# A change to a kernel

A Trainium2 kernel in Tile. Each change is traced through the code before it is run; then its result is given, and at the end why.

## The inputs

The reference program's inputs, by name, type and shape:

~~~text
x: float32 [3125, 256]
src: int32 [103125]
dst: int32 [103125]
edge_attr_16: float32 [103125, 16]
edge_attr_4: float32 [103125, 4]
L0_gnn_Wp: float32 [256, 256]
L0_gnn_a_src: float32 [1, 8, 32]
L0_gnn_a_trg: float32 [1, 8, 32]
L0_gnn_Wskip: float32 [256, 256]
L0_gnn_bias: float32 [256]
L0_mix_Wqkv: float32 [256, 768]
L0_mix_Wproj: float32 [256, 256]
L0_mix_bproj: float32 [256]
L0_mix_ln_g: float32 [256]
L0_mix_ln_b: float32 [256]
L0_mix_Wg1: float32 [256, 64]
L0_mix_bg1: float32 [64]
L0_mix_Wg2: float32 [64, 256]
L0_mix_bg2: float32 [256]
L0_ffn_gamma: float32 [256]
L0_ffn_beta: float32 [256]
L0_ffn_Wr: float32 [256, 8]
L0_ffn_br: float32 [8]
L0_ffn_W1: float32 [8, 256, 512]
L0_ffn_b1: float32 [8, 512]
L0_ffn_W2: float32 [8, 512, 256]
L0_ffn_b2: float32 [8, 256]
L1_gnn_W1: float32 [4, 64, 256]
L1_gnn_a1: float32 [4, 128]
L1_gnn_W2: float32 [256, 256]
L1_gnn_a2: float32 [512]
L1_mix_Wq: float32 [256, 256]
L1_mix_Wk: float32 [256, 256]
L1_mix_Wv: float32 [256, 256]
L1_mix_Wm: float32 [256, 256]
L1_mix_W1: float32 [512, 512]
L1_mix_W2: float32 [512, 256]
L1_mix_g1: float32 [256]
L1_mix_b1: float32 [256]
L1_mix_g2: float32 [256]
L1_mix_b2: float32 [256]
L1_ffn_sW1: float32 [256, 256]
L1_ffn_sb1: float32 [256]
L1_ffn_sW2: float32 [256, 128]
L1_ffn_sb2: float32 [128]
L1_ffn_sW3: float32 [128, 256]
L1_ffn_sb3: float32 [256]
L1_ffn_eW1: float32 [4, 256, 128]
L1_ffn_eb1: float32 [4, 128]
L1_ffn_eW2: float32 [4, 128, 64]
L1_ffn_eb2: float32 [4, 64]
L1_ffn_eW3: float32 [4, 64, 256]
L1_ffn_eb3: float32 [4, 256]
L1_ffn_gW: float32 [256, 4]
L1_ffn_gb: float32 [4]
L2_gnn_W: float32 [256, 256]
L2_gnn_att_src: float32 [4, 64]
L2_gnn_att_dst: float32 [4, 64]
L2_gnn_bias: float32 [256]
L2_gnn_gamma: float32 [256]
L2_gnn_beta: float32 [256]
L2_mix_Wq: float32 [256, 256]
L2_mix_Wkv: float32 [512, 256]
L2_mix_Wproj: float32 [256, 256]
L2_mix_bproj: float32 [256]
L2_ffn_Wr: float32 [256, 8]
L2_ffn_br: float32 [8]
L2_ffn_W1: float32 [8, 256, 256]
L2_ffn_b1: float32 [8, 256]
L2_ffn_g1: float32 [8, 256]
L2_ffn_be1: float32 [8, 256]
L2_ffn_m1: float32 [8, 256]
L2_ffn_v1: float32 [8, 256]
L2_ffn_W2: float32 [8, 256, 256]
L2_ffn_b2: float32 [8, 256]
L2_ffn_g2: float32 [8, 256]
L2_ffn_be2: float32 [8, 256]
L2_ffn_m2: float32 [8, 256]
L2_ffn_v2: float32 [8, 256]
L2_ffn_Wo: float32 [8, 256, 256]
L2_ffn_bo: float32 [8, 256]
L3_gnn_W_n: float32 [256, 256]
L3_gnn_attn_l: float32 [8, 32, 4]
L3_gnn_attn_r: float32 [8, 32, 4]
L3_gnn_attn_m: float32 [8, 16, 4]
L3_mix_kln_weight: float32 [8, 1, 32]
L3_mix_kln_bias: float32 [8, 1, 32]
L3_mix_vln_weight: float32 [8, 1, 32]
L3_mix_vln_bias: float32 [8, 1, 32]
L3_ffn_W1: float32 [256, 1024]
L3_ffn_b1: float32 [1024]
L3_ffn_Wg: float32 [1024, 8]
L3_ffn_bg: float32 [8]
L3_ffn_Wd: float32 [8, 1024, 256]
L3_ffn_bd: float32 [8, 256]
~~~

## The kernel

This version passes the check below. Parts that the changes do not touch are left out, as marked.

~~~python
from contextlib import ExitStack
import numpy as np
import concourse.bacc as bacc
import concourse.bass as bass
import concourse.tile as tile
from concourse import mybir
from concourse.bass_utils import run_bass_kernel_spmd
F32 = mybir.dt.float32
BF16 = mybir.dt.bfloat16
I32 = mybir.dt.int32
I16 = mybir.dt.int16
U8 = mybir.dt.uint8
AF = mybir.ActivationFunctionType
OP = mybir.AluOpType
# ... lines 15 to 19 left out
TP = 125
NT = N // TP
C = 256
# ... lines 23 to 31 left out
NS = -(-N // P)
GN = 5
NG = N // GN
SEG = 256
# ... lines 36 to 52 left out
class Net:
    def __init__(self, ctx, tc, ins):
# ... lines 55 to 59 left out
        self.norms = ctx.enter_context(tc.tile_pool(name="norms", bufs=7))
# ... lines 61 to 67 left out
        self.above = c.tile([P, P], F32, name="above")
        nc.vector.tensor_scalar(self.above, d, 0.0, None, op0=OP.is_gt)
# ... lines 70 to 77 left out
    def sort_edges(self):
# ... lines 79 to 81 left out
        with ExitStack() as s:
# ... lines 83 to 134 left out
            for k in range(NCH):
# ... lines 136 to 179 left out
                for j in range(CH):
                    st = nc.gpsimd.indirect_dma_start(
                        out=self.rec, out_offset=bass.IndirectOffsetOnAxis(ap=pos[:, j:j + 1], axis=0),
                        in_=rec[:, j, :], in_offset=None)
                    tc.declare_no_dep(st.ins, group="rec", reason="each edge has a place of its own")
                    tc.add_to_no_dep_group("rec", st.ins)
# ... lines 186 to 189 left out
        self.same = c.tile([P, NE], F32, name="same")
# ... lines 191 to 254 left out
        for i, (t0, nt) in enumerate(groups):
# ... lines 256 to 286 left out
    def gnn_nodes(self, name, xT, H, EC):
# ... lines 288 to 293 left out
        with ExitStack() as s:
# ... lines 295 to 299 left out
            for t in range(NT):
# ... lines 301 to 311 left out
                st = nc.gpsimd.indirect_dma_start(
                    out=self.eterm, out_offset=bass.IndirectOffsetOnAxis(ap=self.first_i[:, t:t + 1], axis=0),
                    in_=ed[:, t, :], in_offset=None)
                tc.declare_no_dep(st.ins, group="e_" + name, reason="each node has a row of its own")
                tc.add_to_no_dep_group("e_" + name, st.ins)
# ... lines 317 to 329 left out
    def gnn_edges(self, name, H, EC, slope, masked=False):
# ... lines 331 to 339 left out
        with ExitStack() as s:
# ... lines 341 to 347 left out
            for k in range(NCH):
# ... lines 349 to 384 left out
                nc.scalar.activation(f, f, AF.Exp)
                nc.vector.tensor_sub(l, l, m[:, 1:, :])
                nc.scalar.activation(l, l, AF.Exp)
# ... lines 388 to 414 left out
            nc.scalar.activation(x, x, AF.Exp)
# ... lines 416 to 429 left out
    def gnn_gather(self, att, sums, carry, H, eps=None, loop_slope=None):
# ... lines 431 to 434 left out
        with ExitStack() as s:
# ... lines 436 to 441 left out
            for t0 in range(0, NT, G):
# ... lines 443 to 450 left out
                if loop_slope is not None:
# ... lines 452 to 461 left out
                    both.append(own)
# ... lines 463 to 466 left out
                for g in both:
                    nc.vector.tensor_sub(g[:, :, HW:], g[:, :, HW:], top)
                    nc.scalar.activation(g[:, :, HW:], g[:, :, HW:], AF.Exp)
                    v = g[:, :, :HW].rearrange("p t (h d) -> p t h d", h=H)
                    nc.vector.tensor_mul(v, v, g[:, :, HW:][:, :, :, None].to_broadcast([TP, G, H, D + 1]))
                    vs.append(v)
# ... lines 473 to 480 left out
            if eps is not None:
# ... lines 482 to 492 left out
                nc.scalar.activation(seen, seen, AF.Exp)
# ... lines 494 to 542 left out
    def moments(self, src, group):
        nc = self.nc
        t0, nt = group
        mv = self.norms.tile([TP, 4, 2], F32, name="mv")
        for t in range(nt):
            st = self.norms.tile([TP, nc.vector.BN_STATS_DIM], F32, name="bn_st")
            nc.vector.bn_stats(st, src[:, t0 + t, :])
            nc.vector.bn_aggr(mv[:, t, :], st)
        return mv
    def normed(self, out, src, group, mv):
        nc = self.nc
        t0, nt = group
        rstd = self.norms.tile([TP, 4], F32, name="rstd")
        nc.scalar.activation(rstd[:, :nt], mv[:, :nt, 1], AF.Sqrt, bias=self.eps5[:TP], scale=1.0)
        nc.vector.reciprocal(rstd[:, :nt], rstd[:, :nt])
        for t in range(nt):
            nc.vector.tensor_scalar(out[:, t0 + t, :], src[:, t0 + t, :], mv[:, t, 0:1], rstd[:, t:t + 1],
                                    op0=OP.subtract, op1=OP.mult)
    def layernorm_twice(self, out, src, group):
        nc = self.nc
        w = self.norms
        t0, nt = group
        mv = w.tile([TP, 4, 2], F32, name="mv")
        for t in range(nt):
            st = w.tile([TP, nc.vector.BN_STATS_DIM], F32, name="bn_st")
            nc.vector.bn_stats(st, src[:, t0 + t, :])
            nc.vector.bn_aggr(mv[:, t, :], st)
        rstd = w.tile([TP, 4], F32, name="rstd")
        nc.scalar.activation(rstd[:, :nt], mv[:, :nt, 1], AF.Sqrt, bias=self.eps10[:TP], scale=1.0 + 1e-5)
        nc.vector.reciprocal(rstd[:, :nt], rstd[:, :nt])
        for t in range(nt):
            nc.vector.tensor_scalar(out[:, t0 + t, :], src[:, t0 + t, :], mv[:, t, 0:1], rstd[:, t:t + 1],
# ... lines 575 to 586 left out
        at = pool.tile([TP, n], F32, name="at_" + tag)
# ... lines 588 to 590 left out
    def top2(self, pool, v):
# ... lines 592 to 599 left out
        nc.scalar.activation(w2, w2, AF.Exp)
# ... lines 601 to 610 left out
    def exponents(self, pool, v):
# ... lines 612 to 617 left out
        nc.scalar.activation(p, p, AF.Exp)
# ... lines 619 to 651 left out
    def elu_plus_1(self, pool, out, p, tag):
        nc = self.nc
        shape = list(out.shape)
        e = pool.tile(shape, F32, name="elu_e" + tag)
        nc.scalar.activation(e, p, AF.Exp)
        r = pool.tile(shape, F32, name="elu_r" + tag)
        nc.scalar.activation(r, p, AF.Relu)
        nc.vector.scalar_tensor_tensor(out, e, 1.0, r, op0=OP.min, op1=OP.add)
    def mix0(self, x, xn, xT):
        nc, tc = self.nc, self.tc
        with ExitStack() as s:
# ... lines 663 to 692 left out
            with tc.tile_pool(name="m0k", bufs=1) as kp:
# ... lines 694 to 703 left out
                for m in range(KC):
                    nc.scalar.activation(kT[:, m, :], kT[:, m, :], AF.Exp, bias=mx[:, m:m + 1], scale=1.0)
# ... lines 706 to 793 left out
    def keys_values(self, c, w, x, xn, xT, wkv, work, add=lambda i: None):
# ... lines 795 to 797 left out
        with tc.tile_pool(name="la1", bufs=1, space=PSUM) as ps1, tc.tile_pool(name="la4", bufs=3, space=PSUM) as ps, \
# ... lines 799 to 806 left out
            for t in range(NT):
# ... lines 808 to 824 left out
                if t > 1 and need <= min(done, NT):
                    need = next(work, 0)
# ... lines 827 to 846 left out
    def mix1(self, x, xn, xT, work=iter(()), results=None):
        nc, tc = self.nc, self.tc
        with ExitStack() as s:
# ... lines 850 to 881 left out
                    p = ps.tile([TP, 2, C], F32, name="p_t")
# ... lines 883 to 886 left out
            def network(t0, nt):
# ... lines 888 to 891 left out
                    p = ps.tile([P, 512], F32, name="p_t")
# ... lines 893 to 898 left out
                for f in range(4):
                    p = ps.tile([P, 512], F32, name="p_q")
                    self.mm(p[:, :n], [(w1[:, k, f * P:(f + 1) * P], both[k]) for k in range(4)])
                    nc.scalar.activation(h[:, f, :n], p[:, :n], AF.Relu)
                for t in range(0, nt, 2):
                    m = min(2, nt - t)
                    p = ps.tile([TP, 2, C], F32, name="p_t")
# ... lines 906 to 914 left out
            for i in range(len(GROUPS) + 1):
                if i < len(GROUPS):
                    message(*GROUPS[i])
                next(work, None)
                if i:
                    network(*GROUPS[i - 1])
                next(work, None)
    def elu(self, w, att, t0=0, nt=NT):
# ... lines 923 to 948 left out
    def ffn1(self, x, xn, xT, weights):
        nc, tc = self.nc, self.tc
        E = 4
        with ExitStack() as s:
# ... lines 953 to 977 left out
            for i, (t0, nt) in enumerate(GROUPS):
# ... lines 979 to 982 left out
                for m in range(KC):
                    p = ps.tile([P, 512], F32, name="p_tr")
                    self.mm(p[:, :n], [(s1[:, k, m * P:(m + 1) * P], xT[:, k, cs]) for k in range(KC)])
                    nc.scalar.activation(h1[:, m, :n], p[:, :n], AF.Relu, bias=sb1[:, m:m + 1], scale=1.0)
# ... lines 987 to 989 left out
                nc.scalar.activation(h2[:, :n], p[:, :n], AF.Relu, bias=sb2[:, 0:1], scale=1.0)
                wf = turned(i)
                pairs = []
                for j in range(E // 2):
                    hs = []
                    for e in (2 * j, 2 * j + 1):
                        p = ps.tile([P, 512], F32, name="p_tr")
                        self.mm(p[:, :n], [(e1[:, e, k, :], xT[:, k, cs]) for k in range(KC)])
                        hs.append(w.tile([P, 512], F32, name="h1e"))
                        nc.scalar.activation(hs[-1][:, :n], p[:, :n], AF.Relu, bias=eb1[:, e, :], scale=1.0)
# ... lines 1000 to 1005 left out
                    nc.scalar.activation(pair[:, :n], p[:, :n], AF.Relu, bias=eb2[:, j:j + 1], scale=1.0)
                    nc.vector.tensor_mul(pair[:, :n], pair[:, :n], g[:, :n])
                    pairs.append(pair)
# ... lines 1009 to 1015 left out
    def gnn2_out(self, x, xn, att, weights, t0=0, nt=NT):
        nc = self.nc
        for b in range(t0, t0 + nt, 2):
# ... lines 1019 to 1024 left out
            mv = self.moments(a, (0, n))
            yield
            self.normed(a, a, (0, n), mv)
# ... lines 1028 to 1033 left out
    def mix2(self, x, xn, xT, work=iter(())):
        nc, tc = self.nc, self.tc
        with ExitStack() as s:
# ... lines 1037 to 1048 left out
            for i in range(len(GROUPS) + 1):
                if i < len(GROUPS):
                    msgs[i] = self.queries(w, ps, xT, wq, kv, den, finish, *GROUPS[i])
                next(work, None)
# ... lines 1053 to 1056 left out
                        p = ps.tile([TP, 2, C], F32, name="p_t")
# ... lines 1058 to 1068 left out
        g, be, m, var, b = (v[:, i] for i in range(5))
# ... lines 1070 to 1090 left out
        t0, nt = GROUPS[0]
# ... lines 1092 to 1097 left out
    def ffn2(self, x, xn, xT, weights, tail=None, between=None):
        nc, tc = self.nc, self.tc
        E = 8
        with ExitStack() as s:
# ... lines 1102 to 1105 left out
            wfs, mid, hid, mv = {}, {}, {}, {}
# ... lines 1107 to 1112 left out
            def layer(i, e, l, h):
# ... lines 1114 to 1116 left out
                for m in range(KC):
                    p = ps.tile([P, 512], F32, name="p_tr")
                    self.mm(p[:, :n], [((w1, w2)[l][:, e, k, m * P:(m + 1) * P], h[k]) for k in range(KC)])
                    nc.scalar.activation(o[:, m, :n], p[:, :n], AF.Relu, bias=b[:, e, m:m + 1], scale=g[:, e, m:m + 1])
# ... lines 1121 to 1124 left out
            def second(i, e):
                hid[i, e] = layer(i, e, 1, mid.pop((i, e)))
            def third(i, e):
                t0, nt = GROUPS[i]
                h = hid.pop((i, e))
# ... lines 1130 to 1148 left out
            def aside(i, e):
                if i + 1 < len(GROUPS):
                    t0, nt = GROUPS[i + 1]
                    if e == 0:
                        mv[i] = self.moments(x, GROUPS[i + 1])
                    if e == 1:
                        self.normed(xn, x, GROUPS[i + 1], mv[i])
# ... lines 1156 to 1165 left out
                if tail and i == 0:
                    for _ in range(3):
                        next(tail, None)
# ... lines 1169 to 1192 left out
        for t0, nt in GROUPS:
# ... lines 1194 to 1239 left out
        for t0 in range(0, NT, 2):
# ... lines 1241 to 1297 left out
class Dense(Net):
    def prepare(self, pool, xT):
# ... lines 1300 to 1302 left out
        with ExitStack() as s:
# ... lines 1304 to 1314 left out
            at = w.tile([TP, GN], F32, name="at")
# ... lines 1316 to 1368 left out
            while group:
# ... lines 1370 to 1378 left out
            ends = w.tile([TP, 2, 16], F32, name="ends")
            for i, op in enumerate((OP.max, OP.min)):
                nc.vector.tensor_reduce(ends[:, i, :], p_ends.rearrange("p t e -> p e t"), AX.X, op)
            p = ps.tile([16, 2, TP], F32, name="p_e")
            both = w.tile([16, 2], F32, name="both_ends")
            for i, op in enumerate((OP.max, OP.min)):
                nc.tensor.transpose(p[:, i, :], ends[:, i, :], self.ident[:TP, :TP])
# ... lines 1386 to 1408 left out
    def begin(self, pool, x, xn, xT):
        nc, tc = self.nc, self.tc
        self.ctx_d = self.dram.tile([P, KC * (P + 1)], F32, name="ctx_d")
        with ExitStack() as s:
# ... lines 1413 to 1419 left out
            next(checks)
# ... lines 1421 to 1435 left out
            next(checks, None)
# ... lines 1437 to 1440 left out
    def context_tile(self, w, ps, p_ctx, xT, wkv, t):
# ... lines 1442 to 1447 left out
        nc.scalar.activation(ek, p[:, :C], AF.Exp)
# ... lines 1449 to 1490 left out
    def counts(self, pieces, later):
# ... lines 1492 to 1494 left out
        B = 10
        with ExitStack() as s:
# ... lines 1497 to 1504 left out
            for i in range(2):
                seg.append(w.tile([P, P, 2 * B], BF16, name="oh_lo").rearrange("p a b -> p (a b)").bitcast(F32)[:TP].rearrange("p (g s) -> p g s", s=SEG))
                self.part_dma(nc.scalar if i else nc.sync, seg[i], self.seg_d[i])
            for i, name in enumerate(("lo_t", "key_t")):
# ... lines 1509 to 1516 left out
                by_edge.append(t)
# ... lines 1518 to 1528 left out
            for step, g0 in enumerate(order):
# ... lines 1530 to 1562 left out
                while done < (step + 1) * PIECES0 // steps:
                    next(work, None)
# ... lines 1565 to 1625 left out
    def node_pieces(self, nodes, name, xT, H, slope, w, ps, logs=None):
# ... lines 1627 to 1631 left out
        es = w.tile([P, NS, H], F32, name="es")
        nc.gpsimd.memset(es[:, NS - 1, :], 0.0)
        nc.gpsimd.memset(zs[:, NS - 1, :], 0.0)
        nc.gpsimd.memset(zs[:, :, HW:], 0.0)
        yield GROUPS[0][1]
        at = 0
        for t0, nt in GROUPS:
            cs = slice(t0 * TP, (t0 + nt) * TP)
            p = ps.tile([P, 512], F32, name="p_a")[:H, :nt * TP]
            self.mm(p, [(gw[:, k, C + H:], xT[:, k, cs]) for k in range(KC)])
            q = w.tile([64, 512], F32, name="hg")[:H, :nt * TP]
            nc.scalar.activation(q, p, AF.Exp, scale=1.0 - slope)
            nc.sync.dma_start(q_d[:, cs], q)
            if logs:
                e = w.tile([P, KC, 512], F32, name="gate")[:H, 0, :nt * TP]
                nc.scalar.activation(e, p, AF.Copy)
                nc.sync.dma_start(logs[1][:, cs], e)
            yield t0 + nt
            while at < NS and min((at + 1) * P, N) <= (t0 + nt) * TP:
                t, at = at, at + 1
                n = min(P, N - t * P)
                p = ps.tile([P, 512], F32, name="p_a")[:, :C + H]
                self.mm(p[:n], [(xT[:, k, t * P:t * P + n], gw[:, k, :C + H]) for k in range(KC)])
                zh = zs[:n, t, :HW].rearrange("p (h d) -> p h d", h=H)
                nc.scalar.activation(zh[:, :, :D], p[:n, :C].rearrange("p (h d) -> p h d", h=H), AF.Copy)
                nc.vector.tensor_copy(es[:n, t, :], p[:n, C:])
                yield t0 + nt + (4 if at < NS and min((at + 1) * P, N) > (t0 + nt) * TP else 0)
        nc.scalar.activation(bar, es, AF.Exp, scale=slope - 1.0)
        if logs:
            nc.gpsimd.tensor_copy(logs[0][:, 0], es)
            nc.gpsimd.tensor_scalar(logs[0][:, 1], es, slope - 1.0, None, op0=OP.mult)
        nc.scalar.activation(es, es, AF.Exp)
        nc.vector.tensor_scalar(es, es, 2.0 ** -30, None, op0=OP.mult)
        yield
        for h in range(H):
            zh = zs[:, :, h * (D + 1):(h + 1) * (D + 1)]
            nc.vector.tensor_mul(zh[:, :, :D], zh[:, :, :D], es[:, :, h:h + 1].to_broadcast([P, NS, D]))
            nc.vector.tensor_copy(zh[:, :, D], es[:, :, h])
            if h % 2:
                yield
    def dense_nodes(self, c, name, xT, H, slope):
        nodes = self.nodes(c, name, H)
        with self.tc.tile_pool(name="dn", bufs=1) as w, self.tc.tile_pool(name="dnp", bufs=4, space=PSUM) as ps:
            for _ in self.node_pieces(nodes, name, xT, H, slope, w, ps):
                pass
        return nodes
    def beside(self, c, name, xT, H, slope, mix):
        nodes = self.nodes(c, name, H)
        with self.tc.tile_pool(name="dn", bufs=1) as w, self.tc.tile_pool(name="dnp", bufs=1, space=PSUM) as ps:
            work = self.node_pieces(nodes, name, xT, H, slope, w, ps)
            mix(work)
            for _ in work:
                pass
        return nodes
    def weigh(self, w, q, bar, a, n, K, width=875):
        pt = w.tile([P, width], F32, name="pt")
        self.nc.vector.scalar_tensor_tensor(pt[:K, :n], q, bar, a[:K, :n], op0=OP.max, op1=OP.mult)
        return pt
    def count_tile(self, w, t, d0, n, loops, width=875):
        nc = self.nc
        K = min(P, N - t * P)
        a = w.tile([P, width], U8, name="a")
        nc.sync.dma_start(a[:K, :n], self.count_d[t, :K, d0:d0 + n])
        if loops:
            lo, hi = max(t * P, d0), min(t * P + K, d0 + n)
            if lo < hi:
                nc.vector.tensor_add(a[:K, lo - d0:hi - d0], a[:K, lo - d0:hi - d0], self.ident[:K, lo - t * P:hi - t * P])
        return a, K
    def dense_pairs(self, att, nodes, then):
        nc, tc = self.nc, self.tc
        H, D = 8, 32
        W = D + 1
        zs, bar, q_d, log_s, log_d = nodes
        ENGINES = {mybir.EngineType.PE, mybir.EngineType.DVE, mybir.EngineType.Activation, mybir.EngineType.Pool, mybir.EngineType.SP}
        with ExitStack() as s:
            wq = s.enter_context(tc.tile_pool(name="daq", bufs=3))
            wa = s.enter_context(tc.tile_pool(name="daa", bufs=4))
            wp = s.enter_context(tc.tile_pool(name="dap", bufs=4))
            wo = s.enter_context(tc.tile_pool(name="dao", bufs=2))
            we = s.enter_context(tc.tile_pool(name="dae", bufs=2))
            ps_n = s.enter_context(tc.tile_pool(name="dapn", bufs=3, space=PSUM))
# ... lines 1713 to 1725 stand in the diff
            def products(accs, ps, name, t0, nt, h0, t, K, pts):
                for b, (a, k) in enumerate(split(nt)):
                    if t == 0:
                        accs.append(ps.tile([P, 512], F32, name=name))
                    for i in range(2):
                        z = (h0 + i) * W
                        nc.tensor.matmul(accs[b][64 * i:64 * i + 64, :k * TP], zs[:K, t, z:z + 64], pts[i][:K, a * TP:(a + k) * TP],
                                         start=(t == 0), stop=(t == NS - 1))
            def finish(accs, t0, nt, h0):
                os = []
                for acc, (a, k) in zip(accs, split(nt)):
# ... lines 1737 to 1742 stand in the diff
                            nc.tensor.transpose(p[:, j, :], o[:, j * TP:(j + 1) * TP], self.ident)
                        yield
                        v = p[:, :k].rearrange("p t (j d) -> p t j d", d=64)
                        inv = wo.tile([TP, 4, 2], F32, name="inv")[:, :k]
                        nc.vector.tensor_scalar(inv, v[:, :, :, D], 1e-30, None, op0=OP.max)
                        nc.vector.reciprocal(inv, inv)
# ... lines 1749 to 1757 stand in the diff
                nc.sync.dma_start(qs[u, i], dview(q_d, (h0 + i) * N + t0 * TP, [[0, P], [1, nt * TP]]))
            def near_counts(n):
                (t0, nt), _ = near[n // NS]
                counts[n] = self.count_tile(wa, n % NS, t0 * TP, nt * TP, False, 9 * TP)
            def near_weigh(n):
                u, t = divmod(n, NS)
                (_, nt), h0 = near[u]
                a, K = counts.pop(n)
                pts[n] = [self.weigh(wp, qs[u, i][:K], bar[:K, t, h0 + i:h0 + i + 1], a, nt * TP, K, width=9 * TP) for i in range(2)]
            def near_sums(n):
                u, t = divmod(n, NS)
                (t0, nt), h0 = near[u]
                if t == 0:
                    accs[u] = []
                products(accs[u], ps_n, "p_n", t0, nt, h0, t, min(P, N - t * P), pts.pop(n))
                if t == NS - 1:
                    finish(accs.pop(u), t0, nt, h0)
            f0, nf = FAR0
            nq = nf * TP
            def far_rows(u, i):
                logs[u, i] = wq.tile([P, nq], F32, name="q_log")
                nc.sync.dma_start(logs[u, i], dview(log_d, (2 * u + i) * N + f0 * TP, [[0, P], [1, nq]]))
            def far_counts(m):
                t = m % NS
                K = min(P, N - t * P)
                fars[m] = wa.tile([P, nq], BF16, name="a_far", bufs=3)
                nc.sync.dma_start(fars[m][:K], self.far_d[t, :K, :])
            def far_weigh(m):
                u, t = divmod(m, NS)
                K = min(P, N - t * P)
                a = fars.pop(m)
                out = []
                for i in range(2):
                    h = slice(2 * u + i, 2 * u + i + 1)
                    f = wp.tile([P, nq], F32, name="pt_far")
                    nc.scalar.activation(f[:K], logs[u, i][:K], AF.Relu, bias=log_s[:K, 0, t, h])
                    nc.scalar.activation(f[:K], f[:K], AF.Exp, bias=log_s[:K, 1, t, h], scale=1.0 - 0.2)
                    nc.gpsimd.tensor_tensor(f[:K], f[:K], a[:K], OP.mult)
                    out.append(f)
                far_pts[m] = out
            def far_sums(m):
                u, t = divmod(m, NS)
                if t == 0:
                    far_accs[u] = []
                products(far_accs[u], ps_f, "p_f", f0, nf, 2 * u, t, min(P, N - t * P), far_pts.pop(m))
                if t == NS - 1:
                    finish(far_accs.pop(u), f0, nf, 2 * u)
            near = [(c, h0) for c in NEAR0 for h0 in range(0, H, 2)]
            NN, NF = len(near) * NS, H // 2 * NS
            qs, counts, pts, accs, logs, fars, far_pts, far_accs = ({} for _ in range(8))
            with tc.manual_schedule(engines=ENGINES):
                near_rows(0, 0)
                near_counts(0)
                near_rows(0, 1)
                for i in range(2):
                    far_rows(0, i)
                for m in range(2):
                    far_counts(m)
                for n in range(1, 3):
                    near_counts(n)
                m = 0
                for n in range(NN + 1):
                    if n < NN:
                        u, t = divmod(n, NS)
                        near_weigh(n)
                        if n + 3 < NN:
                            near_counts(n + 3)
                        if t in (12, NS - 1) and u + 1 < len(near):
                            near_rows(u + 1, int(t > 12))
                    if m <= NF and 9 * n >= 16 * m:
                        if m < NF:
                            far_weigh(m)
                            if m + 2 < NF:
                                far_counts(m + 2)
                            v, k = divmod(m, NS)
                            if v + 1 < H // 2:
                                if k == 12:
                                    far_rows(v + 1, 0)
                                if k == NS - 1:
                                    far_rows(v + 1, 1)
                        if m:
                            far_sums(m - 1)
                        m += 1
# ... lines 1841 to 1847 stand in the diff
        H, D = 4, 64
        W = D + 1
        zs, bar, q_d = nodes
        with ExitStack() as s:
            wq = s.enter_context(tc.tile_pool(name="daq", bufs=6))
            wa = s.enter_context(tc.tile_pool(name="daa", bufs=4))
            wp = s.enter_context(tc.tile_pool(name="dap", bufs=7))
            wo = s.enter_context(tc.tile_pool(name="dao", bufs=1))
            ps1 = s.enter_context(tc.tile_pool(name="dap1", bufs=1, space=PSUM))
            ps = s.enter_context(tc.tile_pool(name="dapp", bufs=2, space=PSUM))
            work = iter(())
            for t0, nt in ((0, 6), (6, 6), (12, 6), (18, 7)):
                d0, n = t0 * TP, nt * TP
                half = (nt + 1) // 2
                banks = [(0, half * TP), (half * TP, n)]
                qs = []
                for i in range(4):
                    qs.append(wq.tile([P, 875], F32, name="q_head"))
                    nc.scalar.dma_start(qs[i][:, :n], dview(q_d, i * N + d0, [[0, P], [1, n]]))
                acc = [ps1.tile([P, 2, 512], F32, name=f"acc{i}") for i in range(3)]
                with tc.manual_schedule(engines={mybir.EngineType.PE}):
                    for t in range(NS):
                        a, K = self.count_tile(wa, t, d0, n, loops)
                        pts = [self.weigh(wp, qs[i][:K, :n], bar[:K, t, i:i + 1], a, n, K) for i in range(4)]
                        st = dict(start=(t == 0), stop=(t == NS - 1))
                        for i0 in (0, 2):
                            for b, (b0, b1) in enumerate(banks):
                                for i in range(i0, i0 + 2):
                                    nc.tensor.matmul(acc[i // 2][64 * (i % 2):64 * (i % 2) + 64, b, :b1 - b0],
                                                     zs[:K, t, i * W:i * W + 64], pts[i][:K, b0:b1], **st)
                        for b, (b0, b1) in enumerate(banks):
                            for i in range(4):
                                z = i * W + D
                                nc.tensor.matmul(acc[2][32 * i:32 * i + 32, b, :b1 - b0],
                                                 zs[:K, t, z:z + 32], pts[i][:K, b0:b1], **st)
                        next(work, None)
                for _ in work:
                    pass
                os = []
                for i, p in enumerate(acc):
                    o = wo.tile([P, 2, 512], F32, name=f"o{i}")
                    for b, (b0, b1) in enumerate(banks):
                        nc.scalar.activation(o[:, b, :b1 - b0], p[:, b, :b1 - b0], AF.Copy)
                    os.append(o)
                if early and t0 + nt == NT:
                    early(ps)
                for t in range(nt):
                    b, at = divmod(t, half)
                    p = ps.tile([TP, 3, P], F32, name="p_o")
                    for i, o in enumerate(os):
                        nc.tensor.transpose(p[:, i, :], o[:, b, at * TP:(at + 1) * TP], self.ident)
                    inv = wo.tile([TP, 4], F32, name="inv")
                    v = p[:, :2, :].rearrange("p i (j d) -> p (i j) d", d=64)
                    den = p[:, 2, :].rearrange("p (i j) -> p i j", j=32)[:, :, 0]
                    nc.vector.tensor_scalar(inv, den, 1e-30, None, op0=OP.max)
                    nc.vector.reciprocal(inv, inv)
                    o = att[:, t0 + t, :].rearrange("p (h d) -> p h d", h=4)
                    nc.vector.tensor_mul(o, v, inv[:, :, None].to_broadcast([TP, 4, D]))
                work = then(t0, nt)
            if early:
                return work
            for _ in work:
                pass
    def dense_one(self, x, name, xT, slope):
        nc, tc = self.nc, self.tc
        with ExitStack() as s:
            c = s.enter_context(tc.tile_pool(name="da", bufs=1))
            zs, bar, q_d = self.dense_nodes(c, name, xT, 1, slope)
            q = c.tile([P, N], F32, name="q_all")
            nc.scalar.dma_start(q, dview(q_d, 0, [[0, P], [1, N]]))
            wa = s.enter_context(tc.tile_pool(name="daa", bufs=4))
            wp = s.enter_context(tc.tile_pool(name="dap", bufs=6))
            wo = s.enter_context(tc.tile_pool(name="dao", bufs=4))
            ps = s.enter_context(tc.tile_pool(name="dapp", bufs=2, space=PSUM))
            for t0, nt in GROUPS:
                d0, n = t0 * TP, nt * TP
                acc = [ps.tile([TP, C + 1], F32, name=f"acc{i}") for i in range(nt)]
                for t in range(NS):
                    a, K = self.count_tile(wa, t, d0, n, False)
                    pt = self.weigh(wp, q[:K, d0:d0 + n], bar[:K, t, :], a, n, K)
# ... lines 1928 to 1936 left out
    def edge_weights(self, c):
# ... lines 1938 to 1959 left out
        return src, dst, attn_m, gw, c.tile([TP, NT, EC], F32, name="er"), dst_d
    def edge_attention(self, x, xT, weights, pieces, then):
# ... lines 1962 to 1965 left out
        src, dst, attn_m, gw, er, dst_d = weights
        table = self.dram.tile([N, W], F32, name="tab3")
        with ExitStack() as s:
            with ExitStack() as s2:
# ... lines 1970 to 1973 left out
                for t in range(NT):
# ... lines 1975 to 1979 left out
                    nc.vector.tensor_copy(er[:, t, :], p[:, C + EC:])
# ... lines 1981 to 1995 left out
            def piece():
                while work:
                    try:
                        return next(work[0])
                    except StopIteration:
                        work.pop(0)
# ... lines 2002 to 2029 left out
            def products(i):
                p_m = ps.tile([P, 2 * P], F32, name="p_m")
                for t in [None] + here[i]:
                    for q in range(4):
# ... lines 2034 to 2039 left out
                        elif strips(i, t)[0] <= q < strips(i, t)[1]:
                            nc.tensor.matmul(p_m[s, :], er[:, t, :], hots[i, t][:, qs], start=False, stop=(t == last))
# ... lines 2042 to 2048 left out
            def weights(i):
# ... lines 2050 to 2060 left out
                nc.scalar.activation(weight, e, AF.Exp, scale=1.0 / 3.0)
# ... lines 2062 to 2077 left out
            def divide(i):
                c0, n = steps[i]
                for t in here[i]:
                    if cols[t][1] <= c0 + n:
# ... lines 2082 to 2088 left out
                        for t0, nt in ENDS:
                            if t0 + nt == t + 1:
                                work.append(then(wt, pst, t0, nt))
            last = len(steps)
            with tc.manual_schedule(engines={mybir.EngineType.PE, mybir.EngineType.DVE}):
# ... lines 2094 to 2116 left out
                while work:
                    piece()
    def route(self, c, one, nj):
# ... lines 2120 to 2124 left out
        with ExitStack() as s:
# ... lines 2126 to 2170 left out
            for i, op in enumerate((OP.bitwise_and, OP.logical_shift_right)):
# ... lines 2172 to 2175 left out
                digits.append(d)
# ... lines 2177 to 2234 left out
    def hidden3(self, w, ps, x, room, t0, nt, weights, ones, hid_d):
# ... lines 2236 to 2239 left out
        _, xn, xT = room
        mv = w.tile([TP, nt, 2], F32, name="mv")
        for t in range(nt):
            st = w.tile([TP, nc.vector.BN_STATS_DIM], F32, name="bn_st", bufs=2)
            nc.vector.bn_stats(st, x[:, t0 + t, :])
            nc.vector.bn_aggr(mv[:, t, :], st)
        rstd = w.tile([TP, nt], F32, name="rstd")
        nc.scalar.activation(rstd, mv[:, :, 1], AF.Sqrt, bias=self.eps5[:TP], scale=1.0)
        nc.vector.reciprocal(rstd, rstd)
        for t in range(nt):
            nc.vector.tensor_scalar(xn[:, t, :], x[:, t0 + t, :], mv[:, t, 0:1], rstd[:, t:t + 1],
# ... lines 2251 to 2275 left out
        prob = self.softmax(w, v)
        _, one = self.first_max(w, prob, "1")
        nc.vector.tensor_copy(ones[:, t0:t0 + nt, :], one)
        nc.vector.tensor_mul(one, one, prob)
        share = w.tile([TP, 4], F32, name="share")
        nc.vector.tensor_reduce(share[:, :nt], one, AX.X, OP.add)
        self.part_dma(nc.sync, hid_d[t0 * TP:(t0 + nt) * TP, HID + 1:].rearrange("(t p) f -> p t f", p=TP), x[:, t0:t0 + nt, :])
        yield
        for t in range(nt):
            for i in range(2):
                p = ps.tile([P, 512], F32, name="p_h")
                for f in range(4):
                    nc.tensor.transpose(p[:TP, f * P:(f + 1) * P], h[:, 4 * i + f, t * TP:(t + 1) * TP], self.ident)
                row = w.tile([P, 513], F32, name="hid_row", bufs=4)[:TP]
                nc.scalar.activation(row[:, :512], p[:TP], AF.Copy)
                if i:
                    nc.scalar.activation(row[:, 512:], share[:, t:t + 1], AF.Copy)
                self.part_dma(nc.scalar, hid_d[(t0 + t) * TP:(t0 + t + 1) * TP, i * 512:(i + 1) * 512 + i], row[:, :512 + i])
                yield
    def routed3(self, ones, hid_d, parts, out):
        nc, tc = self.nc, self.tc
        E, F = 8, 8
        NJ = (N + E * (P - 1)) // P
        y_d = self.dram.tile([N + NJ * P, C], F32, name="y_d")
        with ExitStack() as s:
            c = s.enter_context(tc.tile_pool(name="r3", bufs=1))
            more = c.tile([P, F - len(parts), E * C], F32, name="w_d")
            wd = list(parts)
            for f in range(len(parts), F):
                wd.append(more[:, f - len(parts), :])
                self.part3(nc.scalar if f % 2 else nc.sync, wd[f], f)
            bd = self.matrix_rows(c, "L3_ffn_bd")
            node, to, mats = self.route(c, ones, NJ)
            w = s.enter_context(tc.tile_pool(name="r3x", bufs=3))
            ps = s.enter_context(tc.tile_pool(name="r3q", bufs=2, space=PSUM))
            mat, hts, hrs = {}, {}, {}
            def rows(j):
                hr = hrs[j] = w.tile([P, HID + 1 + C], F32, name="hid_tile", bufs=4)
                nc.gpsimd.indirect_dma_start(out=hr, out_offset=None, in_=hid_d,
                                             in_offset=bass.IndirectOffsetOnAxis(ap=node[:, j:j + 1], axis=0))
                hts[j] = w.tile([P, F, P], F32, name="hid_t", bufs=2)
                for i in range(2):
                    p = ps.tile([P, 4, P], F32, name="p_t")
                    for f in range(4):
                        nc.tensor.transpose(p[:, f, :], hr[:, (4 * i + f) * P:(4 * i + f + 1) * P], self.ident)
                    if i:
                        nc.vector.tensor_copy(hts[j][:, 4:, :], p)
                    else:
                        nc.scalar.activation(hts[j][:, :4, :], p, AF.Copy)
            def products(j):
                mat[j] = nc.values_load(mats[0:1, j:j + 1], engines=(mybir.EngineType.PE, mybir.EngineType.DVE), min_val=0, max_val=(E - 1) * C)
                q = ps.tile([P, C], F32, name="p_q")
                self.mm(q, [(hts[j][:, f, :], wd[f][:, bass.ds(mat[j], C)]) for f in range(F)])
                y = w.tile([P, C], F32, name="y_tile")
                nc.vector.tensor_add(y, q, bd[:, bass.ds(mat[j], C)])
                nc.vector.scalar_tensor_tensor(y, y, hrs[j][:, HID:HID + 1], hrs[j][:, HID + 1:], op0=OP.mult, op1=OP.add)
                self.scatter(y_d, to, j, y, "y3")
            with tc.manual_schedule(engines={mybir.EngineType.PE, mybir.EngineType.DVE}):
                for j in range(NJ + 1):
                    if j < NJ:
                        rows(j)
                    if j:
                        products(j - 1)
            for i, q in enumerate((nc.sync, nc.scalar)):
                a, b = i * 1536, (i + 1) * 1536
                q.dma_start(out[a:b, :].rearrange("(p t) f -> p (t f)", t=24), y_d[a:b, :].rearrange("(p t) f -> p (t f)", t=24))
            nc.gpsimd.dma_start(out[3072:N, :], y_d[3072:N, :])
    def matrix_rows(self, pool, name):
        E, n = self.ins[name].shape
        t = pool.tile([P, E * n], F32, name="m_" + name)
        self.nc.scalar.dma_start(t, dview(self.ins[name], 0, [[0, P], [1, E * n]]))
        return t
    def gate0_weights(self, c, hold):
        E = 8
        return (self.weight(c, "L0_ffn_Wr"), self.row(c, "L0_ffn_br"), self.vec(c, "L0_ffn_gamma"), self.vec(c, "L0_ffn_beta"),
                c.tile([TP, 2, NT, E], BF16, name="one_e"), hold.tile([TP, 2, NT], F32, name="share"))
    def outputs0(self, w, ps, x, xn, xT, xn_d, skip, gate, t0, nt):
        nc = self.nc
        E = 8
        wskip, bias = skip
# ... lines 2356 to 2375 stand in the diff
            if k < nt:
                t = t0 + k
                ys[k] = ps.tile([P, 512], F32, name="p_o")[:TP, :C]
                self.mm(ys[k], [(xT[:, i, t * TP:(t + 1) * TP], wskip[:, i, :]) for i in range(KC)] + [(self.ones[:1, :TP], bias)])
            yield
        rstd = w.tile([TP, 9], F32, name="rstd")
        nc.scalar.activation(rstd[:, :nt], mv[:, :nt, 1], AF.Sqrt, bias=self.eps10[:TP], scale=1.0 + 1e-5)
        yield
        nc.vector.reciprocal(rstd[:, :nt], rstd[:, :nt])
        parts = [(a, min(4 if nt == 8 else 3, nt - a)) for a in range(0, nt, 4 if nt == 8 else 3)]
        for a, na in parts:
            for k in range(a, a + na):
                t = t0 + k
                nc.vector.tensor_scalar(xn[:, t, :], x[:, t, :], mv[:, k, 0:1], rstd[:, k:k + 1], op0=OP.subtract, op1=OP.mult)
            self.part_dma(nc.sync, xn_d.rearrange("(p t) f -> p t f", p=TP)[:, t0 + a:t0 + a + na, :], xn[:, t0 + a:t0 + a + na, :])
            yield
            for k in range(KC):
                p = ps.tile([P, 512], F32, name="p_o")
                for t in range(na):
                    nc.tensor.transpose(p[:, t * TP:(t + 1) * TP], xn[:, t0 + a + t, k * P:(k + 1) * P], self.ident[:TP, :TP])
                yield
                nc.vector.tensor_scalar(xT[:, k, (t0 + a) * TP:(t0 + a + na) * TP], p[:, :na * TP], g[:, k:k + 1], b[:, k:k + 1],
                                        op0=OP.mult, op1=OP.add)
        yield
        p = ps.tile([P, 512], F32, name="p_o")[:TP, :nt * E].rearrange("p (t e) -> p t e", e=E)
        for t in range(nt):
            self.mm(p[:, t, :], [(xT[:, k, (t0 + t) * TP:(t0 + t + 1) * TP], wr[:, k, :]) for k in range(KC)])
        yield
        v = w.tile([TP, 9, E], F32, name="score", bufs=1)[:, :nt, :]
        nc.vector.tensor_add(v, p, br[:, None, :].to_broadcast([TP, nt, E]))
        tops = []
        for i in range(2):
            m, one = self.first_max(w, v, "12"[i])
            tops.append(m)
            nc.vector.tensor_copy(ones[:, i, ts, :], one)
            yield
            if not i:
                nc.vector.scalar_tensor_tensor(v, one, -BIG, v, op0=OP.mult, op1=OP.add)
        m1, m2 = tops
        nc.vector.tensor_sub(m2, m2, m1)
        nc.scalar.activation(m2, m2, AF.Exp)
        yield
        yield
        nc.vector.tensor_scalar(m1, m2, 1.0, None, op0=OP.add)
        nc.vector.reciprocal(share[:, 0, ts], m1)
        nc.vector.tensor_mul(share[:, 1, ts], m2, share[:, 0, ts])
        yield
    def routed0_weights(self, c):
        nc, ins = self.nc, self.ins
        E = 8
        w1 = c.tile([P, KC, 2, E, C], F32, name="w1_0")
        w2 = c.tile([P, 4, E, C], F32, name="w2_0")
        b1 = c.tile([P, 2, E, C], F32, name="b1_0")
        for e in range(E):
            for k in range(KC):
                (nc.sync if e % 2 else nc.scalar).dma_start(w1[:, k, :, e, :], ins["L0_ffn_W1"][e, k * P:(k + 1) * P].rearrange("p (i f) -> p i f", i=2))
        for i in range(2):
            nc.scalar.dma_start(b1[:, i], dview(ins["L0_ffn_b1"], i * C, [[0, P], [2 * C, E], [1, C]]))
        for e in range(E):
            (nc.scalar if e % 2 else nc.sync).dma_start(w2[:, :, e, :], ins["L0_ffn_W2"][e].rearrange("(k p) f -> p k f", p=P))
        return w1, w2, b1, self.matrix_rows(c, "L0_ffn_b2")
    def routed0(self, x, xn, xT, xn_d, gate, weights):
        nc, tc = self.nc, self.tc
        E = 8
        NJ = (2 * N + E * (P - 1)) // P
        y_d = self.dram.tile([2 * N + NJ * P, C], F32, name="y0_d")
        _, _, g, b, ones, share = gate
        w1, w2, b1, b2 = weights
        with ExitStack() as s:
            c = s.enter_context(tc.tile_pool(name="r0", bufs=1))
            node, to, mats = self.route(c, ones.rearrange("p i t e -> p (i t) e"), NJ)
            w1v, w2v, b1v = (a.rearrange(q) for a, q in ((w1, "p k i e f -> p k i (e f)"), (w2, "p k e f -> p k (e f)"),
                                                        (b1, "p i e f -> p i (e f)")))
            w = s.enter_context(tc.tile_pool(name="r0x", bufs=2))
            ps = s.enter_context(tc.tile_pool(name="r0q", bufs=2, space=PSUM))
            xrs, pxs, xts, mat, hts, hs = {}, {}, {}, {}, {}, {}
            def fetch(j):
                xrs[j] = w.tile([P, C], F32, name="x_tile", bufs=5)
                nc.gpsimd.indirect_dma_start(out=xrs[j], out_offset=None, in_=xn_d,
                                             in_offset=bass.IndirectOffsetOnAxis(ap=node[:, j:j + 1], axis=0))
# ... lines 2456 to 2471 left out
                p = ps.tile([P, 4, P], F32, name="p_t")
# ... lines 2473 to 2506 left out
    def scatter(self, y_d, to, j, y, group):
        st = self.nc.gpsimd.indirect_dma_start(out=y_d, out_offset=bass.IndirectOffsetOnAxis(ap=to[:, j:j + 1], axis=0),
                                               in_=y, in_offset=None)
        self.tc.declare_no_dep(st.ins, group=group, reason="each place has a row of its own")
        self.tc.add_to_no_dep_group(group, st.ins)
# ... lines 2512 to 2516 left out
        self.xn_all = pool.tile([P, NT, C], F32, name="xn")
        xn = self.xn_all[:TP]
        xT = pool.tile([P, KC, N], F32, name="xT")
        x_v = x_in.rearrange("(t p) c -> p t c", p=TP)
        for i, (t0, nt) in enumerate(((0, 4), (4, 4), (8, 8), (16, 9))):
# ... lines 2522 to 2530 left out
    def layers(self, x, xn, xT, out, late):
# ... lines 2532 to 2555 left out
        norms = self.ffn2_norms(late.enter_context(tc.tile_pool(name="bn2", bufs=1)))
# ... lines 2557 to 2564 left out
        with tc.tile_pool(name="layer3", bufs=1) as lp:
# ... lines 2566 to 2568 left out
            with tc.tile_pool(name="edges", bufs=1, reuse_waits="tile") as ep:
                rest = []
                def between():
                    right.close()
                    rest.extend((self.edge_weights(ep), self.mix3_weights(ep), self.route3_weights(ep)))
                with tc.tile_pool(name="ffn2", bufs=1, reuse_waits="tile") as wp:
                    self.ffn2(x, xn, xT, self.ffn2_weights(wp, norms), tail, between)
                edge, mix, hid = rest
# ... lines 2577 to 2649 left out
    at = np.arange(NR)[:, None] * ROW + np.arange(SEG)[None]
# ... lines 2651 to 2689 left out
~~~

## The check

Each version is built for the chip and then run in the instruction-level simulator with its race detector on. The run must end, and the outputs must be finite and agree with the reference within bounds. A version can fail by a data race, a semaphore race, a deadlock, NaN or inf, wrong values, a read of memory that it has not written, or a refusal by the build. The simulator fills memory that was never written with NaN and refuses most reads of bytes that still belong to an earlier tile. Tile gives a tile its slot at its first write; tiles of one tag take their slots in the order in which the code first writes them, while other ready work may be reordered; a deadlock over slots is found when the kernel is built.

## Change 1, to the kernel above

~~~diff
--- before.py
+++ after.py
@@ -1713,13 +1713,14 @@
             ps_f = s.enter_context(tc.tile_pool(name="dapf", bufs=2, space=PSUM))
             ps_t = s.enter_context(tc.tile_pool(name="dapt", bufs=1, space=PSUM))
             ps = s.enter_context(tc.tile_pool(name="dapp", bufs=2, space=PSUM))
-            todo = []
+            turns, ends = [], []
             def piece():
-                while todo:
-                    try:
-                        return next(todo[0])
-                    except StopIteration:
-                        todo.pop(0)
+                for todo in (turns, ends):
+                    while todo:
+                        try:
+                            return next(todo[0])
+                        except StopIteration:
+                            todo.pop(0)
             def split(nt):
                 k = 3 if nt == 9 else 4
                 return [(a, k) for a in range(0, nt, k)]
@@ -1737,6 +1738,8 @@
                     os.append(wo.tile([P, 4 * TP], F32, name="o", bufs=4))
                     nc.scalar.activation(os[-1][:, :k * TP], acc[:, :k * TP], AF.Copy)
                 def rest():
+                    yield
+                    yield
                     for o, (a, k) in zip(os, split(nt)):
                         p = ps_t.tile([P, 4, P], F32, name="p_t")[:TP]
                         for j in range(k):
@@ -1749,9 +1752,9 @@
                         nc.vector.tensor_mul(att[:, t0 + a:t0 + a + k, h0 * D:(h0 + 2) * D].rearrange("p t (j d) -> p t j d", d=D),
                                              v[:, :, :, :D], inv[:, :, :, None].to_broadcast([TP, k, 2, D]))
                         yield
-                todo.append(rest())
+                turns.append(rest())
                 if h0 + 2 == H:
-                    todo.append(then(we, ps, t0, nt))
+                    ends.append(then(we, ps, t0, nt))
             def near_rows(u, i):
                 (t0, nt), h0 = near[u]
                 qs[u, i] = wq.tile([P, 9 * TP], F32, name="q_head")[:, :nt * TP]
@@ -1841,7 +1844,7 @@
                     if n:
                         near_sums(n - 1)
                     piece()
-                while todo:
+                while turns or ends:
                     piece()
     def dense(self, att, nodes, then, loops=False, early=None):
         nc, tc = self.nc, self.tc
@@ -2356,20 +2359,20 @@
         wr, br, g, b, ones, share = gate
         ts = slice(t0, t0 + nt)
         mv = w.tile([TP, 9, 2], F32, name="mv")
-        ys, es, rs = {}, {}, {}
-        for k in range(nt + 3):
-            if k >= 3:
-                t = t0 + k - 3
-                r = rs.pop(k - 3)
-                nc.vector.scalar_tensor_tensor(r, es.pop(k - 3), 1.0, r, op0=OP.min, op1=OP.add)
-                nc.vector.scalar_tensor_tensor(x[:, t, :], r, -1.0, x[:, t, :], op0=OP.add, op1=OP.add)
+        ys, es = {}, {}
+        for k in range(nt + 4):
+            if k >= 4:
+                t = t0 + k - 4
+                nc.vector.scalar_tensor_tensor(xn[:, t, :], es.pop(k - 4), 1.0, xn[:, t, :], op0=OP.min, op1=OP.add)
+                nc.vector.scalar_tensor_tensor(x[:, t, :], xn[:, t, :], -1.0, x[:, t, :], op0=OP.add, op1=OP.add)
                 st = self.norms.tile([TP, nc.vector.BN_STATS_DIM], F32, name="bn_st")
                 nc.vector.bn_stats(st, x[:, t, :])
-                nc.vector.bn_aggr(mv[:, k - 3, :], st)
+                nc.vector.bn_aggr(mv[:, k - 4, :], st)
             if 2 <= k < nt + 2:
-                es[k - 2], rs[k - 2] = (w.tile([TP, C], F32, name="elu_" + n) for n in "er")
-                for o, f in ((es, AF.Exp), (rs, AF.Relu)):
-                    nc.scalar.activation(o[k - 2], xn[:, t0 + k - 2, :], f)
+                t = t0 + k - 2
+                es[k - 2] = w.tile([TP, C], F32, name="elu_e", bufs=3)
+                nc.scalar.activation(es[k - 2], xn[:, t, :], AF.Exp)
+                nc.scalar.activation(xn[:, t, :], xn[:, t, :], AF.Relu)
             if 1 <= k < nt + 1:
                 t = t0 + k - 1
                 nc.vector.tensor_add(xn[:, t, :], xn[:, t, :], ys.pop(k - 1))
~~~

### Trace

1. The diff, hunk by hunk.
 - `todo` becomes two lists, `turns` and `ends`; `piece()` serves `turns` first.
 - `rest()` gains two leading yields. Its buffers are the SBUF tag "o" (`bufs=4`), "p_t" in `ps_t` (one bank) and "inv".
 - `finish` appends `rest()` to `turns` and `then(...)` to `ends`.
 - The final drain tests both lists.
 - In `outputs0`, tag "elu_r" goes, "elu_e" gets `bufs=3`, Relu is done in place in `xn`, and the last ELU stage moves from lag 3 to lag 4.

2. Numbers. `dense` covers 25 tiles, so N = 25·125 = 3125 and NS = 25. With H = 8 there are 4 head pairs, so NF = 100. The lines defining NEAR0 and FAR0 are left out. Three groups over 25 tiles fit the pools: a far unit that keeps all its accumulators open in `ps_f` (`bufs=2`) has two of them, and a near unit has at most three in `ps_n`. The `9 * TP` tiles and `nt == 9` fit 9+8+8, giving 8 near units and NN = 200.
 Near unit u finishes at n = 25(u+1): 25, 50, 75, 100, 125, 150, 175, 200.
 A far unit finishes in the trip where m = 25(v+1) and 9n ≥ 16m: n = 45, 89, 134, 178.

3. Does `then` read `att` before it is complete? The group's last `rest()` is appended to `turns` before its `then` enters `ends`, and earlier head pairs were appended earlier still. `for todo in (turns, ends):` reaches `ends` only with `turns` empty. All `att` writes of the group therefore precede its output generator in program order, and Tile tracks those dependencies. The question closes.

4. Can the extra yields leave "o" without a slot? `finish` writes o on ScalarE, and the transposes in `rest()` on TensorE free it. If a fifth o is written before any first reader has been issued, ScalarE would wait on TensorE work later in a fixed order, while TensorE waits for the accumulator copies.
 A close pair is near 175 and far 178, with 2 + 2 tiles. Pieces run after the sums of each trip:
 - 175: first empty yield.
 - 176: second empty yield.
 - 177: transposes of o0.
 - 178: far `finish` writes two tiles, before that trip's piece.
 Four slots hold the two near tiles and the two far ones. The second far tile takes the last free slot, and o0's only readers were issued at 177. Those need the ScalarE copy of 175 and the free p_t bank, nothing later. It fits exactly, with no slot to spare.

5. Was an older backlog holding slots at 175? The rest of 150 takes 2 + 2·2 = 6 pieces, trips 150 to 155. `turns` has priority, so a running `then` cannot delay it. The slots are free by 156.
 Far 45, near 50: pieces 45 and 46 are empty, 47 transposes o0, 48 divides, 49 transposes o1. Both readers precede the near copies at 50.
 Far 89 ends by 94, before 100. Near 125 ends at 130, before 134. The near rest from 175 uses 175 to 180; far's six pieces use 181 to 186; near 200 finds no o outstanding. Every pair closes.

6. Does p_t (one bank) cycle? Only the head of `turns` runs, so one `rest()` is active. Its order is transposes, yield, DVE reads, yield. The next transposes wait on DVE instructions already issued. No second user of `ps_t` is printed, and `then` is handed `ps` and `we`.

7. What if a `then` is suspended for a new rest? Far's generator starts around trip 187 and is interrupted at 200 for six pieces. It may hold a "p_o" tile in `ys`. The interrupting code touches "o", "p_t" and "inv" and writes `att` at its own t0 range. Only the head of `ends` runs, so two generators never compete for the two p_o banks. Near's closing generator comes after far's. `while turns or ends` empties both and then ends, because exhausted generators are popped.

8. `outputs0`, loop with nt = 9, `range(13)`.
 - k = 0: `ys[0]`.
 - k = 1: add `ys[0]` into xn; `ys[1]`.
 - k = 2: `es[0]` = Exp, then Relu of tile 0.
 - k = 4: pops `es[0]`, then writes `es[2]`.
 - k = 10: `es[8]`, the last write; at 12, `es[8]` is read and mv row 8 filled.
 Every key is written once and popped once, and `mv[:, k - 4, :]` stays in rows 0 to 8.

9. Is "elu_e" with three slots enough? At k, `es[k-4]` is read before `es[k-2]` is written, so live tiles after the write are k-3 and k-2. Three slots leave one over. Space: five [TP, C] tiles would be the cap of the alternatives; the old 2 + 2 = 4 becomes 3, so the pool shrinks by 1 KiB per partition.

10. Does the in-place Relu spoil Exp's input? `activation(es[k - 2], xn[:, t, :], AF.Exp)` precedes `activation(xn[:, t, :], xn[:, t, :], AF.Relu)` on ScalarE. Tile tracks that read and the overwrite of xn in this order, and elementwise aliasing is exact, so Exp sees the sum. The DVE step computes min(e,1) + relu with output over in1, same address and shape, then −1 + x. That is the old value. All operands are SBUF F32 starting at partition 0, legal for VectorE.

11. Does anyone still need the pre-ELU xn? The following reads are from x (bn_stats, normalization), and `tensor_scalar(xn[:, t, :], x[:, t, :], ...)` overwrites xn before the DMA and transposes. The add at lag 1 touches tile k-1, Relu tile k-2 and the final stage tile k-4: distinct tiles within a trip. Cross-engine order between trips follows from Tile's tracked accesses.

12. SP order: the xn_d stores sit in a fixed queue with count loads. A store waits for DVE work of the same piece; that DVE stream needs counts for the current n, loaded three trips earlier. No cycle forms.

13. Weighing. The riskiest new access is taken to be the second far o copy at trip 178, which takes the last of the four slots. It rests on unseen group sizes, though the pool sizes bound them. Arithmetic, lifetimes and ordering elsewhere hold. The forecast is a pass.

Verdict before the run: it passes the check (chance of passing: 86 in 100).

### Result

The version passed the check. It also gave the right result on a Trainium2 chip.

## Why change 1 passed

A near version deadlocked:

~~~text
DeadlockException: Deadlock detected!
Tile p_t_4793 (needed by I-4794, InstMatmult from kernel.py::1745) is waiting for a slot of tag 'p_t' (without tag= or offset=, a tile's tag is its name) of pool 'dapt' (bufs=1); all of that tag's slots are held by p_t_4715.
Tile pt_far_4865 (needed by I-4866, InstActivation from kernel.py::1795) is waiting for a slot of tag 'pt_far' (without tag= or offset=, a tile's tag is its name) of pool 'dap' (bufs=4); all of that tag's slots are held by pt_far_4773, pt_far_4777, pt_far_4819, pt_far_4823.
[cut]
~~~

From that version to this one:

~~~diff
--- before.py
+++ after.py
@@ -1714,11 +1714,12 @@
             ps_t = s.enter_context(tc.tile_pool(name="dapt", bufs=1, space=PSUM))
             ps = s.enter_context(tc.tile_pool(name="dapp", bufs=2, space=PSUM))
-            todo = []
+            turns, ends = [], []
             def piece():
-                while todo:
-                    try:
-                        return next(todo[0])
-                    except StopIteration:
-                        todo.pop(0)
+                for todo in (turns, ends):
+                    while todo:
+                        try:
+                            return next(todo[0])
+                        except StopIteration:
+                            todo.pop(0)
             def split(nt):
                 k = 3 if nt == 9 else 4
@@ -1752,7 +1753,7 @@
                                              v[:, :, :, :D], inv[:, :, :, None].to_broadcast([TP, k, 2, D]))
                         yield
-                todo.insert(0, rest())
+                turns.append(rest())
                 if h0 + 2 == H:
-                    todo.append(then(we, ps, t0, nt))
+                    ends.append(then(we, ps, t0, nt))
             def near_rows(u, i):
                 (t0, nt), h0 = near[u]
@@ -1844,5 +1845,5 @@
                         near_sums(n - 1)
                     piece()
-                while todo:
+                while turns or ends:
                     piece()
     def dense(self, att, nodes, then, loops=False, early=None):
~~~

The weakest place is the single `p_t` slot of `ps_t` (`bufs=1`). `rest()` transposes into it, yields, and only in its next piece issues the VectorE reads that free it. `manual_schedule`, as its name and this deadlock suggest, keeps each listed engine's instructions in written order, so no second `rest()` may transpose in that gap and put its own VectorE reads ahead of the first one's.

`turns.append(rest())` with `next(todo[0])` ensures this: the older `rest()` is finished before the newer starts. Keeping `ends` apart lets a `rest()` precede a suspended `then`, which does not use `ps_t`.

The near version had `todo.insert(0, rest())`, so a new `rest()` overtook a suspended one. Likely pair, assuming two pieces for a far unit: far finishes at trip 45, with its second transposes at 49 and their reads due at 50. Near finishes at 50 and jumps ahead, two empty pieces pass, and its transposes at 52 want the slot. That fits "all of that tag's slots are held by p_t_4715" for `p_t_4793`: in VectorE's order the reads of the former stand behind those of the latter, which need the blocked transposes. TensorE is then stuck, `far_sums` never frees its inputs, and `pt_far_4865` waits too; the far weighings of trips 52, 54 and 56 fit its ids.

The deciding rule, that a tile waits for its tag's slot and the build finds the cycle, comes from the message; the order comes from the code. The near build gave no program.

The trace in hindsight. The forecast was right. Step 6 decided it: "Only the head of `turns` runs, so one `rest()` is active" is exactly what the near version lacked. Recounting gives far finishes at 45, 89, 134 and 178 and near finishes at every 25 trips, as stated.

Step 13 ranks the second "o" copy at 178 as riskiest; the near run broke on `p_t` instead, which step 6 had closed.

Steps 2, 4, 5 and 7 rest on the left-out NEAR0, FAR0 and group sizes, and step 9's "five [TP, C] tiles would be the cap" has no printed support. The pass settles the doubts over slots and the in-place Relu in the simulator, and the stated chip run gave the right result.

To carry over. When generators share a one-slot tile and yield between its write and its reads under a manual schedule, check whether the queue lets a newer generator run before a suspended one has issued those reads.
